# A change to a kernel

A Trainium2 kernel in raw Bass. Each change is traced through the code before it is run; then its result is given, and at the end why.

## The inputs

The reference program's inputs, by name, type and shape:

~~~text
x: float32 [8, 512, 256]
ctx_1024: float32 [8, 1024, 256]
L0_xattn_cos: float32 [1024, 32]
L0_xattn_sin: float32 [1024, 32]
L0_xattn_ln_lat_g: float32 [256]
L0_xattn_ln_lat_b: float32 [256]
L0_xattn_ln_ctx_g: float32 [256]
L0_xattn_ln_ctx_b: float32 [256]
L0_xattn_Wq: float32 [256, 1024]
L0_xattn_Wkv: float32 [256, 2048]
L0_xattn_Wo: float32 [1024, 256]
L0_xattn_bo: float32 [256]
L0_ffn_shared_up: float32 [1, 256, 1024]
L0_ffn_shared_down: float32 [1, 1024, 256]
L0_ffn_routed_up: float32 [8, 256, 1024]
L0_ffn_routed_down: float32 [8, 1024, 256]
L0_ffn_router_w: float32 [256, 8]
~~~

## The kernel

This version passes the check below. Parts that the changes do not touch are left out, as marked.

~~~python
from contextlib import ExitStack
import concourse.bass as bass
from concourse import mybir
F32 = mybir.dt.float32
F32R = mybir.dt.float32r
I32 = mybir.dt.int32
ALU = mybir.AluOpType
ACT = mybir.ActivationFunctionType
AX = mybir.AxisListType
P = 128
ZERO = 368
EPS = 1e-5
CLIP = 11.0
EXP_HI = 59874.141715197816
EXP_LO = 1.670170079024566e-05
class Shapes:
    def __init__(self, x, ctx, cos, Wq, routed_up):
        self.B, self.N, self.D = x.shape
        self.S = ctx.shape[1]
        self.HD = 2 * cos.shape[1]
        self.INNER = Wq.shape[1]
        self.PAIRS = self.INNER // P
# ... lines 23 to 29 left out
def prepare(nc, sh, x, ctx_in, cos, sin, lat_g, lat_b, ctx_g, ctx_b, Wq, Wkv, Wo, wpack, ctxT, latT, keep):
    KD, KT, QT, PAIRS, D, B = sh.KD, sh.KT, sh.QT, sh.PAIRS, sh.D, sh.B
    with ExitStack() as es:
        def sb(name, shape, dt=F32):
            return es.enter_context(nc.sbuf_tensor(name, shape, dt))
        def ps(name, shape, dt=F32):
            return es.enter_context(nc.psum_tensor(name, shape, dt))
        def sem(name):
            return es.enter_context(nc.semaphore(name))
# ... lines 39 to 45 left out
        T = [dict(
# ... lines 47 to 75 left out
        def rows(ap, b):
            return ap[b].rearrange("(p t) d -> p t d", p=P)
        @block.sync
        def _(sp):
# ... lines 80 to 82 left out
            with nc.allow_non_contiguous_dma(reason="four vectors of 256 values"):
                for n, ap in enumerate((ctx_g, ctx_b, lat_g, lat_b)):
                    sp.dma_start(gb[:, n], ap.rearrange("(k p) -> p k", p=P)).then_inc(s_tabin, 16)
            for n, ap in enumerate((cos, sin)):
                sp.dma_start(trig[:, n], ap.rearrange("(p t) d -> p t d", p=P)).then_inc(s_tabin, 16)
            w3 = w_raw[:].rearrange("p k (t n) -> p k t n", t=3)
            for n, ap in enumerate((Wkv[:, 0:sh.INNER], Wq, Wkv[:, sh.INNER:2 * sh.INNER])):
                sp.dma_start(w3[:, :, n], ap.rearrange("(k p) n -> p k n", p=P)).then_inc(s_w[n], 16)
            for i in range(2):
# ... lines 92 to 120 left out
        def _(pool):
# ... lines 122 to 131 left out
            with pool.Fori(0, B // 2) as h:
# ... lines 133 to 142 left out
                for i in range(2):
                    pool.wait_ge(s_cfull, 8 * h + 4 * i + 5)
                    pool.tensor_tensor(ctx_split[i][:, 1], T[i]["full"][:], ctx_split[i][:, 0].bitcast(F32),
                                       ALU.subtract).then_inc(s_clo[i], 1)
        @block.vector
        def _(v):
# ... lines 149 to 156 left out
            for t in range(3):
                for k in range(KD):
                    v.wait_ge(s_hi, t * KD + k + 1)
                    last = v.tensor_tensor(w_split[:, :, t, 1, k], w4[:, t, k],
                                           w_split[:, :, t, 0, k].bitcast(F32), ALU.subtract)
            last.then_inc(s_lo, 1)
            def stats(src, st, mv, ve, tiles, s_stat, s_var, at):
                for t in range(tiles):
                    last = v.bn_stats(st[:, t], src[:, t])
                last.then_inc(s_stat, 1)
                v.wait_ge(s_stat, 2 * at + 1)
                v.memset(ve[:], EPS)
                for t in range(tiles):
                    last = v.bn_aggr(mv[:, t], st[:, t])
                last.then_inc(s_stat, 1)
                v.wait_ge(s_stat, 2 * at + 2)
                v.tensor_tensor(ve[:], mv[:, :, 1], ve[:], ALU.add).then_inc(s_var, 1)
            def apply(dst, src, mv, r, tiles, s_norm):
                for t in range(tiles):
                    last = v.tensor_scalar(dst[:, t], src[:, t], mv[:, t, 0:1], r[:, t:t + 1], ALU.subtract, ALU.mult)
                last.then_inc(s_norm, 1)
            def low_x(h):
                for i in range(2):
                    v.wait_ge(s_xfull, 4 * h + 2 * i + 3)
                    v.tensor_tensor(lat_split[i][:, 1], T[i]["xfull"][:], lat_split[i][:, 0].bitcast(F32),
                                    ALU.subtract).then_inc(s_xlo, 1)
            def two(h):
                def stats_ctx(i):
                    v.wait_ge(s_cin[i], 16 * h + 16)
                    stats(T[i]["ctx"], T[i]["stats"], T[i]["mv"], T[i]["ve"], KT, s_cstat, s_cvar, 2 * h + i)
                def shift_ctx(i):
                    v.wait_ge(s_crstd, 2 * h + i + 1)
                    v.scalar_tensor_tensor(T[i]["shift"][:], T[i]["mv"][:, :, 0], -1.0, T[i]["r"][:], ALU.mult, ALU.mult).then_inc(s_cshift, 1)
                def stats_x(i):
                    v.wait_ge(s_xin[i], 16 * h + 16)
                    stats(T[i]["x"], T[i]["xstats"], T[i]["xmv"], T[i]["xve"], QT, s_xstat, s_xvar, 4 * h + i)
                def apply_x(i):
                    v.wait_ge(s_xrstd, 4 * h + i + 1)
                    apply(T[i]["xn"], T[i]["x"], T[i]["xmv"], T[i]["xr"], QT, s_xnorm)
# ... lines 196 to 243 left out
        def _(act):
            act.wait_ge(s_tabT, 1)
            for n, dst in enumerate((cosT, sinT)):
                for k in range(2):
                    last = act.activation(dst[:, 512 * k:512 * k + 512], tp[2 * n + k][:].rearrange("p a b -> p (a b)"), ACT.Copy)
            last.then_inc(s_tab, 1)
            act.sem_inc(s_cfull, 1)
            act.sem_inc(s_xfull, 1)
            for t in range(3):
                act.wait_ge(s_w[t], 16)
                for k in range(KD):
                    act.activation(w_split[:, :, t, 0, k], w4[:, t, k], ACT.Copy).then_inc(s_hi, 1)
            act.wait_ge(s_tabin, 16 * 6)
            def scale_shift(full, split, k, cols, src, n):
                how = dict(bias=gb[:, n + 1, k:k + 1], scale=gb[:, n, k:k + 1])
                act.activation(full[:, k, cols], src[:].rearrange("p a b -> p (a b)"), ACT.Identity, **how)
                return act.activation(split[:, 0, k, cols], src[:].rearrange("p a b -> p (a b)"), ACT.Identity, **how)
            with act.Fori(0, B // 2) as h:
                for i in range(2):
# ... lines 263 to 267 left out
                for i in range(2):
                    act.wait_ge(s_clo[i], h + 1)
                    act.wait_ge(s_cout[i], 16 * h + 16)
                    for k in range(KD):
                        for half in range(2):
                            act.wait_ge(s_ctr, 8 * h + 4 * i + 2 * k + half + 1)
                            scale_shift(T[i]["full"], ctx_split[i], k, slice(512 * half, 512 * half + 512),
                                        tp[2 * k + half], 0).then_inc(s_cfull, 1)
                for i in range(2):
                    act.wait_ge(s_xlo, 2 * h + 1)
                    act.wait_ge(s_xout[i], 16 * h + 16)
                    for k in range(KD):
                        act.wait_ge(s_xtr, 4 * h + 2 * i + k + 1)
                        scale_shift(T[i]["xfull"], lat_split[i], k, slice(0, sh.N), tp[4 + k], 2).then_inc(s_xfull, 1)
def attend(nc, sh, x, bo, router_w, wpack, ctxT, latT, start, xn_d, xnT, xs, keep):
    KD, KT, QT, PAIRS, D, B, N, S, HD, E = sh.KD, sh.KT, sh.QT, sh.PAIRS, sh.D, sh.B, sh.N, sh.S, sh.HD, sh.E
    with ExitStack() as es:
        def sb(name, shape, dt=F32):
            return es.enter_context(nc.sbuf_tensor(name, shape, dt))
        def ps(name, shape, dt=F32):
            return es.enter_context(nc.psum_tensor(name, shape, dt))
        def sem(name):
            return es.enter_context(nc.semaphore(name))
        ident, cosT, sinT, wo, ones, logits = (keep[n] for n in ("ident", "cosT", "sinT", "wo", "ones", "logits"))
        STEPS = KT
        PROBS = 4
        DUOS = PAIRS // 2
        VBANKS = KT // 2
        USES = [(("k", 0), ("k", 1), ("v", 0), ("v", 1), ("q", 0))] * PAIRS
        USE_STEP = [(0, 1, 2, 3, 5)] * PAIRS
        NORM = 3
        USES[NORM] += (("t", 0), ("t", 1))
        USE_STEP[NORM] = (0, 1, 2, 3, 4, 5, 6)
        FIRST = 2 * 3 + VBANKS
        BATCH_USES = sum(len(u) for u in USES) + 2
        assert BATCH_USES % 2 == 0
        def uses_before(b, p):
            return b * BATCH_USES + (FIRST + sum(len(u) for u in USES[:p]))
        def bank(p, i):
            return (FIRST + sum(len(u) for u in USES[:p]) + i) % 2
        w = [sb(f"w{i}", [P, 2, 2, KD, P], F32R) for i in range(2)]
        wv = sb("wv", [P, DUOS, 2, KD, 2 * P], F32R)
        HS = S // 2
        ctxs = [sb(f"ctxs{i}", [P, 2, KD, HS], F32R) for i in range(2)]
        lats = sb("lats", [P, 2, KD, N], F32R)
        kT = sb("kT", [P, S])
        kT_swap = sb("kT_swap", [P, S])
        k_rope = sb("k_rope", [P, S])
        k_split = sb("k_split", [P, 2, S], F32R)
        k_st = [sb(f"k_st{i}", [P, 2, S], F32R) for i in range(2)]
        v_nat = [sb(f"v_nat{i}", [P, KT, 2 * P]) for i in range(2)]
        qT = sb("qT", [P, N])
        q_split = sb("q_split", [P, 2, N], F32R)
        q_st = [sb(f"q_st{i}", [P, 2, 2, N], F32R) for i in range(2)]
        probs = [sb(f"probs{i}", [P, 2, N]) for i in range(PROBS)]
        p_sum = sb("p_sum", [P, 2, N])
        u_sb = sb("u_sb", [P, N])
        rden = sb("rden", [P, N])
        o = sb("o", [P, PAIRS, N])
        x_in = sb("x_in", [P, QT, D])
        x_out = sb("x_out", [P, QT, D])
        xn = sb("xn", [P, QT, D])
        xn_T = sb("xn_T", [P, KD, N])
# ... lines 331 to 334 left out
        bo_bc = sb("bo_bc", [P, D])
        scores = [ps(f"scores{i}", [P, 2, N]) for i in range(2)]
        pv_ps = ps("pv_ps", [P, N])
        den_ps = ps("den_ps", [P, N])
        proj = [ps(f"proj{i}", [P, N]) for i in range(2)]
        s_w = [sem(f"s_w1{i}") for i in range(2)]
        s_wv = sem("s_wv")
        s_ctx, s_lat = [sem(f"s_ctx{i}") for i in range(2)], sem("s_lat")
        s_xin = sem("s_xin")
        s_bo = sem("s_bo")
        s_proj = sem("s_proj")
        s_projout = sem("s_projout")
        s_swap = sem("s_swap")
        s_cos, s_sin = sem("s_cos"), sem("s_sin")
        s_rope = sem("s_rope")
        s_khi, s_klo = sem("s_khi"), sem("s_klo")
        s_kst = sem("s_kst")
        s_qhi, s_qlo = sem("s_qhi"), sem("s_qlo")
        s_qst = sem("s_qst")
        s_scores = sem("s_scores")
        s_exp = sem("s_exp")
        s_clip = sem("s_clip")
        s_pv = sem("s_pv")
        s_add = sem("s_add")
        s_u = sem("s_u")
        s_den = sem("s_den")
        s_rden = sem("s_rden")
        s_o = sem("s_o")
# ... lines 363 to 375 left out
        def batches(eng, slot, tail):
            with eng.Fori(0, B) as b:
                for p in range(PAIRS):
                    slot(b, p)
                tail(b)
        @block.sync
        def _(sp):
            def load_w(p, i):
                sp.dma_start(w[i][:].rearrange("p a b k n -> p (a b k n)").bitcast(F32),
                             wpack[p, :, 0:4 * KD * P]).then_inc(s_w[i], 16)
            def load_ctx(b, half):
                src = ctxT[b].rearrange("p (a k n) -> p a k n", a=2, k=KD)[:, :, :, HS * half:HS * half + HS]
                sp.dma_start(ctxs[half][:].bitcast(F32), src).then_inc(s_ctx[half], 16)
            def load_lat(b):
                sp.dma_start(lats[:].rearrange("p a k n -> p (a k n)").bitcast(F32), latT[b]).then_inc(s_lat, 16)
            def exchange():
                for q in range(4):
                    sp.dma_start(kT_swap[32 * q:32 * q + 32], kT[32 * (q ^ 1):32 * (q ^ 1) + 32]).then_inc(s_swap, 16)
            def stack_k(i):
                for head in range(2):
                    for part in range(2):
                        sp.dma_start(k_st[i][64 * part:64 * part + 64, head].bitcast(F32),
                                     k_split[64 * head:64 * head + 64, part].bitcast(F32)).then_inc(s_kst, 16)
            def stack_q(i):
                for head in range(2):
                    for twice in range(2):
                        sp.dma_start(q_st[i][64 * twice:64 * twice + 64, head].bitcast(F32),
                                     q_split[64 * head:64 * head + 64].bitcast(F32)).then_inc(s_qst, 16)
            load_w(0, 0)
            load_ctx(0, 0)
            load_ctx(0, 1)
            load_lat(0)
            load_w(1, 1)
            for p in range(PAIRS):
                half = slice(P * (p % 2), P * (p % 2) + P)
                sp.dma_start(wv[:, p // 2, :, :, half].bitcast(F32),
                             wpack[p, :, 4 * KD * P:].rearrange("p (a k n) -> p a k n", a=2, k=KD)).then_inc(s_wv, 16)
            with nc.allow_non_contiguous_dma(reason="one row to all partitions"):
                sp.dma_start(bo_bc[:], bo.rearrange("(a n) -> a n", a=1).broadcast_to((P, D))).then_inc(s_bo, 16)
                sp.dma_start(rw[:], router_w.rearrange("(k p) e -> p k e", p=P)).then_inc(s_rw, 16)
            sp.sem_inc(s_xnout, 16)
            sp.sem_inc(s_xnTout, 16)
            for i in range(2):
                sp.wait_ge(s_projout, 3 * i + 2)
                exchange()
                sp.wait_ge(s_proj, 3 * i + 3)
                load_w(2 + i, i)
                sp.wait_ge(s_qlo, i + 1)
                stack_q(i)
                sp.wait_ge(s_klo, i + 1)
                stack_k(i)
            def store_norm(to, n):
                sp.wait_ge(s_xn, n)
                sp.dma_start(xn_d[to].rearrange("(p t) d -> p t d", p=P), xn[:]).then_inc(s_xnout, 16)
                sp.wait_ge(s_start, n)
                sp.dma_start(start[to].rearrange("(p t) d -> p t d", p=P), x_out[:]).then_inc(s_out, 16)
            def store_parts(to, n):
                sp.wait_ge(s_xnlo, n)
                sp.dma_start(xnT[to], xn_split[:].rearrange("p a k n -> p (a k n)").bitcast(F32)).then_inc(s_xnTout, 16)
            def slot(b, p):
                sp.wait_ge(s_projout, uses_before(b, p) + 2)
                exchange()
                if p == PAIRS - 3:
                    load_ctx((b + 1) % B, 0)
                    sp.wait_ge(s_proj, uses_before(b, p) + 4)
                    load_ctx((b + 1) % B, 1)
                sp.wait_ge(s_proj, uses_before(b, p) + 5)
                load_w((p + 4) % PAIRS, p % 2)
                if p == PAIRS - 3:
                    load_lat((b + 1) % B)
                sp.wait_ge(s_klo, b * PAIRS + (p + 3))
                stack_k(p % 2)
                sp.wait_ge(s_qlo, b * PAIRS + (p + 3))
                stack_q(p % 2)
                if p == 0:
                    sp.dma_start(x_in[:], x[b].rearrange("(p t) d -> p t d", p=P)).then_inc(s_xin, 16)
                if p == NORM:
                    store_norm((b + (B - 1)) % B, b + 1)
                if p == NORM + 1:
                    store_parts((b + (B - 1)) % B, b + 1)
            batches(sp, slot, lambda b: None)
            store_norm(B - 1, B + 1)
            store_parts(B - 1, B + 1)
            sp.wait_ge(s_rw, 16)
            sp.wait_ge(s_out, 16 * (B + 1))
            sp.wait_ge(s_xnout, 16 * (B + 2))
            sp.wait_ge(s_xnTout, 16 * (B + 2))
            sp.wait_ge(s_lat, 16 * (B + 1))
            sp.wait_ge(s_kst, 64 * (B * PAIRS + 2))
            sp.wait_ge(s_qst, 64 * (B * PAIRS + 2))
            for i in range(2):
                sp.wait_ge(s_ctx[i], 16 * (B + 1))
                sp.wait_ge(s_w[i], 16 * (2 + B * PAIRS // 2))
        @block.gpsimd
        def _(pool):
            flat = xs.rearrange("r n d -> (r n d)").rearrange("(c p z) -> c p z", p=P, z=ZERO)
            PARTS = flat.shape[0] // B
            assert PARTS * B == flat.shape[0] and PARTS <= PAIRS
            pool.memset(neg_half[:], -0.5)
            pool.memset(x_out[:], 0.0).then_inc(s_zeroed, 1)
            pool.wait_ge(s_zeroed, 1)
            def rstd(n):
                pool.wait_ge(s_nvar, n)
                pool.tensor_tensor(n_rstd[:], n_var[:], neg_half[:], ALU.pow).then_inc(s_nrstd, 1)
            def low_norm(first):
                pool.wait_ge(s_projout, first + 2)
                pool.tensor_tensor(xn_split[:, 1], xn_T[:], xn_split[:, 0].bitcast(F32), ALU.subtract).then_inc(s_xnlo, 1)
            def times_sin():
                pool.tensor_tensor(kT_swap[:], kT_swap[:], sinT[:], ALU.mult).then_inc(s_sin, 1)
# ... lines 485 to 487 left out
            def slot(b, p):
                pool.wait_ge(s_swap, b * (64 * PAIRS) + 64 * (p + 3))
                times_sin()
                if p < PARTS:
                    pool.dma_start(flat[b * PARTS + p], keep["zero"][:]).then_inc(s_zero, 16)
                if p == NORM - 2:
                    rstd(b + 1)
                if p == NORM:
                    low_norm(uses_before(b, p) + 5)
# ... lines 497 to 501 left out
        def _(pe):
            pe.sem_inc(s_pv, PROBS)
            def products(out, stationary, moving):
                n = 0
                for k in range(KD):
                    for a, m in ((0, 0), (0, 1), (1, 0)):
                        last = pe.matmul(out, stationary(a, k), moving(m, k), start=n == 0, stop=n == 3 * KD - 1)
                        n += 1
                return last
            def project(i, to, which, rows):
                products(proj[to][:], lambda a, k: w[i][:, which, a, k],
                         lambda m, k: rows[:, m, k]).then_inc(s_proj, 1)
            def project_v(duo, vbank, to):
                for t in range(2):
                    tile = slice((2 * (vbank % 2) + t) * P, (2 * (vbank % 2) + t + 1) * P)
                    last = products(proj[to][:, 256 * t:256 * t + 256], lambda a, k: ctxs[vbank // 2][:, a, k, tile],
                                    lambda m, k: wv[:, duo, m, k])
                last.then_inc(s_proj, 1)
            def score(i, j):
                for head in range(2):
                    for part in range(2):
                        last = pe.matmul(scores[j % 2][:, head], k_st[i][:, head, j * P:(j + 1) * P],
                                         q_st[i][:, head, part], start=part == 0, stop=part == 1)
                last.then_inc(s_scores, 1)
            for half in range(2):
                pe.wait_ge(s_ctx[half], 16)
            pe.wait_ge(s_lat, 16)
            for i in range(2):
                pe.wait_ge(s_w[i], 16)
                for n in range(3):
                    if 3 * i + n >= 2:
                        pe.wait_ge(s_projout, 3 * i + n - 1)
                    project(i, (3 * i + n) % 2, n // 2, ctxs[n] if n < 2 else lats)
            pe.wait_ge(s_wv, 16 * PAIRS)
            for n in range(VBANKS):
                pe.wait_ge(s_projout, n + 5)
                project_v(0, n, n % 2)
            pe.wait_ge(s_kst, 64)
            pe.wait_ge(s_qst, 64)
            for j in range(2):
                score(0, j)
            pe.wait_ge(s_rw, 16)
            def transpose_norm(k, to, n):
                pe.wait_ge(s_xn, n)
                for t in range(QT):
                    last = pe.transpose(proj[to][:, t * P:(t + 1) * P], xn[:, t, k * P:(k + 1) * P], ident[:])
                last.then_inc(s_proj, 1)
            def route(ready, pairs_before):
                pe.wait_ge(s_projout, ready)
                pe.wait_ge(s_rden, pairs_before)
                for t in range(QT):
                    for k in range(KD):
                        last = pe.matmul(den_ps[:, t * E:(t + 1) * E], xn_T[:, k, t * P:(t + 1) * P], rw[:, k],
                                         start=k == 0, stop=k == KD - 1)
                last.then_inc(s_lg, 1)
            def slot(b, p):
                first = uses_before(b, p)
                def ahead(j):
                    pe.wait_ge(s_exp, b * (PAIRS * STEPS) + (p * STEPS + j + 1))
                    if j == STEPS - 2:
                        pe.wait_ge(s_kst, b * (64 * PAIRS) + 64 * (p + 2))
                        pe.wait_ge(s_qst, b * (64 * PAIRS) + 64 * (p + 2))
                    if j < STEPS - 2:
                        score(p % 2, j + 2)
                    else:
                        score((p + 1) % 2, j + 2 - STEPS)
                def projections(j):
                    if p == NORM + 1 and j == 4:
                        route(first, b * PAIRS + (p + 1))
                    if j not in USE_STEP[p]:
                        return
# ... lines 573 to 581 left out
                    if kind == "t":
                        transpose_norm(n, bank(p, i), b + 1)
                    elif kind == "v":
                        project_v((p // 2 + 1) % DUOS, 2 * (p % 2) + n, bank(p, i))
                    else:
                        project(p % 2, bank(p, i), 0 if kind == "k" else 1, ctxs[n] if kind == "k" else lats)
                def weigh(j):
                    pe.wait_ge(s_clip, b * (PAIRS * STEPS) + (p * STEPS + j + 1))
                    if j == 0:
                        pe.wait_ge(s_u, b * PAIRS + (p + 1))
                        pe.wait_ge(s_projout, first)
                    for head in range(2):
                        cols = P * (p % 2) + 64 * head
                        last = pe.matmul(pv_ps[64 * head:64 * head + 64], v_nat[p // 2 % 2][:, j, cols:cols + 64],
                                         probs[j % PROBS][:, head], start=j == 0, stop=j == STEPS - 1)
                    last.then_inc(s_pv, 1)
                for j in range(STEPS):
                    ahead(j)
                    projections(j)
                    weigh(j)
                pe.wait_ge(s_add, b * (PAIRS * STEPS) + (p * STEPS + STEPS + PROBS))
                pe.wait_ge(s_rden, b * PAIRS + (p + 1))
                if p == NORM + 1:
                    pe.wait_ge(s_lgout, b + 1)
                for head in range(2):
                    last = pe.matmul(den_ps[64 * head:64 * head + 64], ones[:], p_sum[:, head], start=True, stop=True)
                last.then_inc(s_den, 1)
            def tail(b):
                for i in range(2):
                    out = proj[bank(PAIRS, i)]
                    pe.wait_ge(s_projout, uses_before(b, PAIRS) + (i - 1))
                    for p in range(PAIRS):
                        if p == PAIRS - 1:
                            pe.wait_ge(s_o, b * PAIRS + (PAIRS + 1))
                        for t in range(2):
                            last = pe.matmul(out[:, 256 * t:256 * t + 256], o[:, p, (2 * i + t) * P:(2 * i + t + 1) * P],
                                             wo[:, p], start=p == 0 and t == 0, stop=p == PAIRS - 1, skip_group_check=True)
                    last.then_inc(s_proj, 1)
            batches(pe, slot, tail)
            for k in range(KD):
                pe.wait_ge(s_projout, uses_before(B, 0) + (k - 1))
                transpose_norm(k, bank(0, k), B + 1)
            route(uses_before(B, 0) + 2, B * PAIRS + 1)
        @block.scalar
        def _(act):
            act.sem_inc(s_u, 1)
            def exponentiate(j):
                act.activation(probs[j % PROBS][:], scores[j % 2][:], ACT.Exp, scale=float(HD) ** -0.5).then_inc(s_exp, 1)
            def copy_k(half, src):
                act.activation(kT[:, 512 * half:512 * half + 512], proj[src][:], ACT.Copy).then_inc(s_projout, 1)
            def copy_q(src):
                act.activation(q_split[:, 0], proj[src][:], ACT.Copy).then_inc(s_qhi, 1)
                act.activation(qT[:], proj[src][:], ACT.Copy).then_inc(s_projout, 1)
            def copy_v(i, vbank, src):
                act.activation(v_nat[i][:, 2 * vbank:2 * vbank + 2].rearrange("p t n -> p (t n)"),
                               proj[src][:], ACT.Copy).then_inc(s_projout, 1)
            for i in range(2):
                for n in range(3):
                    act.wait_ge(s_proj, 3 * i + n + 1)
                    if i == 1 and n == 0:
                        act.wait_ge(s_rope, 1)
                    if i == 1 and n == 2:
                        act.wait_ge(s_qst, 64)
                    if n < 2:
                        copy_k(n, (3 * i + n) % 2)
                    else:
                        copy_q((3 * i + n) % 2)
            for n in range(VBANKS):
                act.wait_ge(s_proj, n + 7)
                copy_v(0, n, n % 2)
            for j in range(2):
                act.wait_ge(s_scores, j + 1)
                exponentiate(j)
            def copy_norm(k, src):
                act.activation(xn_split[:, 0, k], proj[src][:], ACT.Copy)
                act.activation(xn_T[:, k], proj[src][:], ACT.Copy).then_inc(s_projout, 1)
            def copy_logits(to, n):
                act.wait_ge(s_lg, n)
                act.activation(logits[:, bass.ds(to * QT, QT)], den_ps[:, 0:QT * E].rearrange("p (t e) -> p t e", e=E),
                               ACT.Copy).then_inc(s_lgout, 1)
            def slot(b, p):
                first = uses_before(b, p)
                for j in range(STEPS):
                    g = p * STEPS + j + 2
                    act.wait_ge(s_scores, b * (PAIRS * STEPS) + (g + 1))
                    act.wait_ge(s_pv, b * (PAIRS * STEPS) + (g + 1))
                    act.wait_ge(s_add, b * (PAIRS * STEPS) + (g + 1))
                    exponentiate(g % STEPS)
                    if p == NORM + 1 and j == 4:
                        copy_logits((b + (B - 1)) % B, b + 1)
                    if j in USE_STEP[p]:
                        i = USE_STEP[p].index(j)
                        kind, n = USES[p][i]
                        act.wait_ge(s_proj, first + i + 1)
                        if kind == "k":
                            if n == 0:
                                act.wait_ge(s_rope, b * PAIRS + (p + 2))
                            copy_k(n, bank(p, i))
                        elif kind == "q":
                            act.wait_ge(s_qst, b * (64 * PAIRS) + 64 * (p + 2))
                            copy_q(bank(p, i))
                        elif kind == "t":
                            if n == 0:
                                act.wait_ge(s_xnTout, b * 16 + 16)
                            copy_norm(n, bank(p, i))
                        else:
                            if n == 0:
                                act.wait_ge(s_pv, b * (PAIRS * STEPS) + (p * STEPS + PROBS))
                            copy_v((p // 2 + 1) % 2, 2 * (p % 2) + n, bank(p, i))
                act.wait_ge(s_pv, b * (PAIRS * STEPS) + (p * STEPS + STEPS + PROBS))
                act.wait_ge(s_o, b * PAIRS + (p + 1))
                act.activation(u_sb[:], pv_ps[:], ACT.Copy).then_inc(s_u, 1)
            def tail(b):
                for i in range(2):
                    act.wait_ge(s_proj, uses_before(b, PAIRS) + (i + 1))
                    if i == 0:
                        act.wait_ge(s_out, b * 16 + 16)
                    act.activation(x_out[:, 2 * i:2 * i + 2].rearrange("p t d -> p (t d)"),
                                   proj[bank(PAIRS, i)][:], ACT.Copy).then_inc(s_projout, 1)
            batches(act, slot, tail)
            act.wait_ge(s_xnTout, 16 * (B + 1))
            for k in range(KD):
                act.wait_ge(s_proj, uses_before(B, 0) + k + 1)
                copy_norm(k, bank(0, k))
            copy_logits(B - 1, B + 1)
        @block.vector
        def _(v):
            v.sem_inc(s_add, PROBS)
            v.sem_inc(s_rden, 1)
            v.sem_inc(s_o, 1)
            def clip(j):
                pr = probs[j % PROBS][:]
                v.tensor_scalar(pr, pr, EXP_LO, EXP_HI, ALU.max, ALU.min).then_inc(s_clip, 1)
            def times_cos():
                v.tensor_tensor(k_rope[:], kT[:], cosT[:], ALU.mult).then_inc(s_cos, 1)
            def add_rope():
                v.tensor_tensor(k_rope[:], k_rope[:], kT_swap[:], ALU.add).then_inc(s_rope, 1)
            def high_k():
                v.tensor_copy(k_split[:, 0], k_rope[:]).then_inc(s_khi, 1)
            def low_k():
                v.tensor_tensor(k_split[:, 1], k_rope[:], k_split[:, 0].bitcast(F32), ALU.subtract).then_inc(s_klo, 1)
            def low_q():
                v.tensor_tensor(q_split[:, 1], qT[:], q_split[:, 0].bitcast(F32), ALU.subtract).then_inc(s_qlo, 1)
            for i in range(2):
                v.wait_ge(s_projout, 3 * i + 2)
                if i == 1:
                    v.wait_ge(s_klo, 1)
                times_cos()
                v.wait_ge(s_projout, 3 * i + 3)
                low_q()
                v.wait_ge(s_sin, i + 1)
                v.wait_ge(s_cos, i + 1)
                add_rope()
                v.wait_ge(s_rope, i + 1)
                if i == 1:
                    v.wait_ge(s_kst, 64)
                high_k()
                v.wait_ge(s_khi, i + 1)
                low_k()
            for j in range(2):
                v.wait_ge(s_exp, j + 1)
                clip(j)
            v.wait_ge(s_bo, 16)
            def norm_stats(m):
                for t in range(QT):
                    last = v.bn_stats(n_stats[:, t], x_out[:, t])
                last.then_inc(s_nstat, 1)
                v.wait_ge(s_nstat, 2 * m - 1)
                v.memset(n_var[:], EPS)
                for t in range(QT):
                    last = v.bn_aggr(n_mv[:, t], n_stats[:, t])
                last.then_inc(s_nstat, 1)
                v.wait_ge(s_nstat, 2 * m)
                v.tensor_tensor(n_var[:], n_mv[:, :, 1], n_var[:], ALU.add).then_inc(s_nvar, 1)
            def norm(m):
                v.wait_ge(s_nrstd, m)
                v.wait_ge(s_xnout, 16 * m)
                for t in range(QT):
                    last = v.tensor_scalar(xn[:, t], x_out[:, t], n_mv[:, t, 0:1], n_rstd[:, t:t + 1], ALU.subtract, ALU.mult)
                last.then_inc(s_xn, 1)
            def add_norm(m):
                v.wait_ge(s_xn, m)
                v.tensor_tensor(x_out[:], x_out[:], xn[:], ALU.add).then_inc(s_start, 1)
            v.wait_ge(s_zeroed, 1)
            def slot(b, p):
                first, n = uses_before(b, p), b * PAIRS
                def clip_ahead(j):
                    v.wait_ge(s_exp, b * (PAIRS * STEPS) + (p * STEPS + j + 3))
                    clip((j + 2) % STEPS)
                def add_up(j):
                    g = b * (PAIRS * STEPS) + (p * STEPS + j + 2)
                    v.wait_ge(s_clip, g)
                    if j == 0:
                        v.tensor_tensor(p_sum[:], probs[0][:], probs[1][:], ALU.add).then_inc(s_add, 2)
                    else:
                        v.wait_ge(s_add, g - 1 + PROBS)
                        v.tensor_tensor(p_sum[:], p_sum[:], probs[(j + 1) % PROBS][:], ALU.add).then_inc(s_add, 1)
                for j in range(STEPS):
                    if j < STEPS - 2:
                        clip_ahead(j)
                        add_up(j)
                    elif j == STEPS - 2:
                        add_up(j)
                        clip_ahead(j)
                    else:
                        clip_ahead(j)
                    if j == 2:
                        v.wait_ge(s_projout, first + 2)
                        times_cos()
                    elif j == 4:
                        v.wait_ge(s_sin, n + (p + 3))
                        v.wait_ge(s_cos, n + (p + 3))
                        add_rope()
                    elif j == 5:
                        v.wait_ge(s_rope, n + (p + 3))
                        v.wait_ge(s_kst, b * (64 * PAIRS) + 64 * (p + 2))
                        high_k()
                    elif j == 6:
                        v.wait_ge(s_khi, n + (p + 3))
                        low_k()
                        v.wait_ge(s_projout, first + 5)
                        low_q()
                    if p == NORM - 2 and j == 1:
                        norm_stats(b + 1)
                    if p == NORM - 1 and j == 1:
                        norm(b + 1)
                    if p == NORM - 1 and j == 3:
                        add_norm(b + 1)
                    if p == 1 and j == 5:
                        v.wait_ge(s_xin, b * 16 + 16)
                        v.tensor_tensor(x_in[:], x_in[:], bo_bc[:].unsqueeze(1).broadcast_to((P, QT, D)), ALU.add).then_inc(s_bias, 1)
# ... lines 813 to 819 left out
            def tail(b):
                v.wait_ge(s_projout, uses_before(b, PAIRS) + 2)
                v.wait_ge(s_bias, b + 1)
                v.tensor_tensor(x_out[:], x_out[:], x_in[:], ALU.add).then_inc(s_x1, 1)
# ... lines 824 to 828 left out
def experts(nc, sh, start, xn_d, xnT, xs, ys, shared_up, shared_down, routed_up, routed_down, out, ffn):
    KD, QT, D, B, N, E, F = sh.KD, sh.QT, sh.D, sh.B, sh.N, sh.E, sh.F
    FT = F // P
    NT = B * QT
    TILES = sh.TILES
    LATE = 2
    HEAD = B - LATE
    with ExitStack() as es:
        def sb(name, shape, dt=F32):
            return es.enter_context(nc.sbuf_tensor(name, shape, dt))
        def sem(name):
            return es.enter_context(nc.semaphore(name))
# ... lines 841 to 851 left out
        before = sb("before", [P, E, E])
# ... lines 853 to 872 left out
        def ps(name, shape):
            return es.enter_context(nc.psum_tensor(name, shape, F32))
        hp = [ps(f"hp{i}", [P, N]) for i in range(4)]
        yp = ps("yp", [P, QT, D])
        tp = [ps(f"ftp{k}", [P, QT, P]) for k in range(KD)]
        rank_ps = [bank[:].rearrange("p a b -> p (a b)")[:, 0:NT * E] for bank in tp]
        s_cc, s_const = sem("f_cc"), sem("f_const")
        s_accin = sem("f_accin")
# ... lines 881 to 885 left out
        STAGES = len(stage)
# ... lines 887 to 906 left out
        def _(sp):
            def load_raw(i, up_ap, down_ap):
                if up_ap is not None:
                    sp.dma_start(raw[i][0][:].rearrange("p (k f) -> p k f", k=KD), up_ap.rearrange("(k p) f -> p k f", p=P)).then_inc(s_raw[i], 16)
                if down_ap is not None:
                    sp.dma_start(raw[i][1][:].rearrange("p (c n) -> p c n", n=D), down_ap.rearrange("(c p) n -> p c n", p=P)).then_inc(s_raw[i], 16)
            def load_expert(r, i):
                if isinstance(r, int) and r >= TILES:
                    return load_raw(i, shared_up[0], shared_down[0])
                e = sp.value_load(tile_ei[0:1, bass.ds(r, 1)], min_val=0, max_val=E - 1)
                load_raw(i, routed_up[e], routed_down[e])
            def load_rows(r, i):
                src = xn_d[HEAD + r - TILES] if isinstance(r, int) and r >= TILES else xs[r]
                sp.dma_start(rows[i][:], src.rearrange("(p t) d -> p t d", p=P)).then_inc(s_rows[i], 16)
            def load_shared(b, i):
                sp.dma_start(xT[i][:].rearrange("p a k n -> p (a k n)").bitcast(F32), xnT[b]).then_inc(s_shT[i], 16)
# ... lines 923 to 942 left out
            def store(r):
                sp.wait_ge(s_y, HEAD + r + 1)
                sp.dma_start(ys[r].rearrange("(p t) d -> p t d", p=P), y_sb[:]).then_inc(s_yout, 16)
# ... lines 946 to 967 left out
        def _(pool):
# ... lines 969 to 981 left out
            for f in range(FT + 2):
                pool.wait_ge(s_hhi, f + 1)
                pool.tensor_tensor(hid_split[f % 4][:, 1], hid[f % 2][:], hid_split[f % 4][:, 0].bitcast(F32),
                                   ALU.subtract).then_inc(s_hlo, 1)
            for b in range(STAGES):
                pool.dma_start(stage[b][:], xn_d[b].rearrange("(p t) d -> p t d", p=P)).then_inc(s_stage[b], 16)
# ... lines 988 to 1027 left out
        def batch_of(T, r):
            if r is None:
                return T
            return HEAD + r - TILES if isinstance(r, int) and r >= TILES else None
        @block.tensor
        def _(pe):
            def rank_rows():
                pe.wait_ge(s_const, 1)
                pe.wait_ge(s_r, R_BOTH)
                for bank, m in zip(rank_ps, (tri, all_ones)):
                    last = pe.matmul(bank, m[:], both[:].rearrange("p t e -> p (t e)"), start=True, stop=True)
                last.then_inc(s_rm, 1)
            def up_product(u, wu, f, read):
                if not isinstance(read, int) or read > 0:
                    pe.wait_ge(s_hhi, read)
                n = 0
                for k in range(KD):
                    for wp, xp in ((0, 0), (0, 1), (1, 0)):
                        last = pe.matmul(hp[f % 4][:], up[wu][:, wp, k * F + f * P:k * F + (f + 1) * P], xT[u][:, xp, k],
                                         start=n == 0, stop=n == 3 * KD - 1)
                        n += 1
                last.then_inc(s_up, 1)
# ... lines 1050 to 1064 left out
            def transpose_rows(r, u, k):
                pe.wait_ge(s_rows[u], 16 * (k + 1))
                if not isinstance(r, int) or r > 0:
                    pe.wait_ge(s_xlo, r)
                for kd in range(KD):
                    for q in range(QT):
                        last = pe.transpose(tp[kd][:, q], rows[u][:, q, kd * P:(kd + 1) * P], ident[:])
                last.then_inc(s_tr, 1)
# ... lines 1073 to 1096 left out
        def _(act):
            act.wait_ge(s_r, R_MAXED)
            act.activation(probs[:], probs[:], ACT.Exp).then_inc(s_re, 1)
            def weight_chunk(u, wu, f):
                n, q = f // 4, f % 4
                act.activation((up, down)[n][wu][:, 0, 512 * q:512 * q + 512], raw[u][n][:, 512 * q:512 * q + 512],
                               ACT.Copy).then_inc(s_whi, 1)
            def hidden(g, f):
                act.wait_ge(s_up, g + 1)
                act.activation(hid[f % 2][:], hp[f % 4][:], ACT.Gelu)
                act.activation(hid_split[f % 4][:, 0], hp[f % 4][:], ACT.Gelu).then_inc(s_hhi, 1)
# ... lines 1108 to 1115 left out
            def body(T, u, r, nxt, n, k):
# ... lines 1117 to 1126 left out
                if batch_of(T, r) is None:
                    act.wait_ge(s_dn, FT * T + FT)
                    act.wait_ge(s_yout, 16 * r + 16)
                    act.activation(y_sb[:], yp[:], ACT.Copy).then_inc(s_y, 1)
            tiles(act, body)
        @block.vector
        def _(v):
            step = [0]
            def then(ins):
                step[0] += 1
                ins.then_inc(s_r, 1)
                v.wait_ge(s_r, step[0])
            def weight_chunk(u, wu, f, at):
                n, q = f // 4, f % 4
                v.wait_ge(s_whi, at + f + 1)
                dst = (up, down)[n][wu]
                v.tensor_tensor(dst[:, 1, 512 * q:512 * q + 512], raw[u][n][:, 512 * q:512 * q + 512],
                                dst[:, 0, 512 * q:512 * q + 512].bitcast(F32), ALU.subtract).then_inc(s_wlo, 1)
            def hidden(g, f):
                v.wait_ge(s_hhi, g + 1)
                v.tensor_tensor(hid_split[f % 4][:, 1], hid[f % 2][:], hid_split[f % 4][:, 0].bitcast(F32),
                                ALU.subtract).then_inc(s_hlo, 1)
            def over_e(ap):
                return ap.unsqueeze(2).broadcast_to((P, NT, E))
# ... lines 1151 to 1202 left out
            def split_rows(r, u, T, i):
                bank = tp[i % 2][:].rearrange("p a b -> p (a b)")
                if i == 0:
                    v.wait_ge(s_tr, r + 1)
                    v.wait_ge(s_up, FT * T)
                if i < 2:
                    v.tensor_copy(xT[u][:, 0, i], bank).then_inc(s_xhi, 1)
                    return
                v.wait_ge(s_xhi, 2 * r + 2)
                last = v.tensor_tensor(xT[u][:, 1, i - 2], bank, xT[u][:, 0, i - 2].bitcast(F32), ALU.subtract)
                if i == 3:
                    last.then_inc(s_xlo, 1)
            def combine(b):
                i = b % 2
                v.wait_ge(s_gat[i], 16 * 2 * QT * (b // 2 + 1))
                for n in range(2):
                    for t in range(QT):
                        q = b * QT + t
                        last = v.scalar_tensor_tensor(acc[:, q], gat[i][n][:, t], gate[n][:, q:q + 1], acc[:, q], ALU.mult, ALU.add)
                    if n == 0:
                        last.then_inc(s_half, 1)
                        v.wait_ge(s_half, b + 1)
                last.then_inc(s_comb, 1)
            COMBINE = ((TILES, 7), (TILES + 1, 3), (TILES + 1, 6))
            def body(T, u, r, nxt, n, k):
# ... lines 1228 to 1239 left out
                if b is not None:
                    v.wait_ge(s_dn, FT * T + FT)
                    part = acc[:, bass.ds(b * QT, QT)]
                    v.tensor_tensor(part, yp[:], part, ALU.add).then_inc(s_y, 1)
            tiles(v, body)
            v.wait_ge(s_y, B + TILES)
            for b in range(len(COMBINE), B):
                combine(b)
R_MAXED = 2
R_BOTH = 10
R_READ = 26
def build(nc, x, ctx_1024, cos, sin, lat_g, lat_b, ctx_g, ctx_b, Wq, Wkv, Wo, bo,
          shared_up, shared_down, routed_up, routed_down, router_w, out):
    sh = Shapes(x, ctx_1024, cos, Wq, routed_up)
    KD, PAIRS, B, N, D = sh.KD, sh.PAIRS, sh.B, sh.N, sh.D
    def dram(name, shape):
        return nc.dram_tensor(name, shape, F32, kind="Internal").ap()
# ... lines 1257 to 1264 left out
    with ExitStack() as es:
        def sb(name, shape, dt=F32):
            return es.enter_context(nc.sbuf_tensor(name, shape, dt))
        ident = sb("ident", [P, P])
        logits = sb("logits", [P, B * sh.QT, sh.E])
        with ExitStack() as es1:
            def sb1(name, shape, dt=F32):
                return es1.enter_context(nc.sbuf_tensor(name, shape, dt))
# ... lines 1273 to 1278 left out
_INS = ["x", "ctx_1024", "L0_xattn_cos", "L0_xattn_sin", "L0_xattn_ln_lat_g", "L0_xattn_ln_lat_b",
        "L0_xattn_ln_ctx_g", "L0_xattn_ln_ctx_b", "L0_xattn_Wq", "L0_xattn_Wkv", "L0_xattn_Wo", "L0_xattn_bo",
        "L0_ffn_shared_up", "L0_ffn_shared_down", "L0_ffn_routed_up", "L0_ffn_routed_down", "L0_ffn_router_w"]
def kernel(**inputs):
# ... lines 1283 to 1287 left out
    for name in _INS:
        a = np.ascontiguousarray(inputs[name])
        arrays[name] = a
        args.append(nc.dram_tensor(name, a.shape, mybir.dt.from_np(a.dtype), kind="ExternalInput").ap())
    out = nc.dram_tensor("out", inputs["x"].shape, F32, kind="ExternalOutput").ap()
# ... lines 1293 to 1295 left out
~~~

## The check

Each version is built for the chip and then run in the instruction-level simulator with its race detector on. The run must end, and the outputs must be finite and agree with the reference within bounds. A version can fail by a data race, a semaphore race, a deadlock, NaN or inf, wrong values, a read of memory that it has not written, or a refusal by the build. The simulator fills memory that was never written with NaN and refuses most reads of bytes that still belong to an earlier tile.

## Change 1, to the kernel above

~~~diff
--- before.py
+++ after.py
@@ -313,12 +313,10 @@
         kT = sb("kT", [P, S])
         kT_swap = sb("kT_swap", [P, S])
         k_rope = sb("k_rope", [P, S])
-        k_split = sb("k_split", [P, 2, S], F32R)
-        k_st = [sb(f"k_st{i}", [P, 2, S], F32R) for i in range(2)]
+        k_split = [sb(f"k_split{i}", [P, 2, S], F32R) for i in range(2)]
         v_nat = [sb(f"v_nat{i}", [P, KT, 2 * P]) for i in range(2)]
         qT = sb("qT", [P, N])
-        q_split = sb("q_split", [P, 2, N], F32R)
-        q_st = [sb(f"q_st{i}", [P, 2, 2, N], F32R) for i in range(2)]
+        q_split = [sb(f"q_split{i}", [P, 2, N], F32R) for i in range(2)]
         probs = [sb(f"probs{i}", [P, 2, N]) for i in range(PROBS)]
         p_sum = sb("p_sum", [P, 2, N])
         u_sb = sb("u_sb", [P, N])
@@ -348,9 +346,7 @@
         s_cos, s_sin = sem("s_cos"), sem("s_sin")
         s_rope = sem("s_rope")
         s_khi, s_klo = sem("s_khi"), sem("s_klo")
-        s_kst = sem("s_kst")
         s_qhi, s_qlo = sem("s_qhi"), sem("s_qlo")
-        s_qst = sem("s_qst")
         s_scores = sem("s_scores")
         s_exp = sem("s_exp")
         s_clip = sem("s_clip")
@@ -391,16 +387,6 @@
             def exchange():
                 for q in range(4):
                     sp.dma_start(kT_swap[32 * q:32 * q + 32], kT[32 * (q ^ 1):32 * (q ^ 1) + 32]).then_inc(s_swap, 16)
-            def stack_k(i):
-                for head in range(2):
-                    for part in range(2):
-                        sp.dma_start(k_st[i][64 * part:64 * part + 64, head].bitcast(F32),
-                                     k_split[64 * head:64 * head + 64, part].bitcast(F32)).then_inc(s_kst, 16)
-            def stack_q(i):
-                for head in range(2):
-                    for twice in range(2):
-                        sp.dma_start(q_st[i][64 * twice:64 * twice + 64, head].bitcast(F32),
-                                     q_split[64 * head:64 * head + 64].bitcast(F32)).then_inc(s_qst, 16)
             load_w(0, 0)
             load_ctx(0, 0)
             load_ctx(0, 1)
@@ -420,10 +406,6 @@
                 exchange()
                 sp.wait_ge(s_proj, 3 * i + 3)
                 load_w(2 + i, i)
-                sp.wait_ge(s_qlo, i + 1)
-                stack_q(i)
-                sp.wait_ge(s_klo, i + 1)
-                stack_k(i)
             def store_norm(to, n):
                 sp.wait_ge(s_xn, n)
                 sp.dma_start(xn_d[to].rearrange("(p t) d -> p t d", p=P), xn[:]).then_inc(s_xnout, 16)
@@ -443,10 +425,6 @@
                 load_w((p + 4) % PAIRS, p % 2)
                 if p == PAIRS - 3:
                     load_lat((b + 1) % B)
-                sp.wait_ge(s_klo, b * PAIRS + (p + 3))
-                stack_k(p % 2)
-                sp.wait_ge(s_qlo, b * PAIRS + (p + 3))
-                stack_q(p % 2)
                 if p == 0:
                     sp.dma_start(x_in[:], x[b].rearrange("(p t) d -> p t d", p=P)).then_inc(s_xin, 16)
                 if p == NORM:
@@ -461,8 +439,6 @@
             sp.wait_ge(s_xnout, 16 * (B + 2))
             sp.wait_ge(s_xnTout, 16 * (B + 2))
             sp.wait_ge(s_lat, 16 * (B + 1))
-            sp.wait_ge(s_kst, 64 * (B * PAIRS + 2))
-            sp.wait_ge(s_qst, 64 * (B * PAIRS + 2))
             for i in range(2):
                 sp.wait_ge(s_ctx[i], 16 * (B + 1))
                 sp.wait_ge(s_w[i], 16 * (2 + B * PAIRS // 2))
@@ -518,10 +494,11 @@
                                     lambda m, k: wv[:, duo, m, k])
                 last.then_inc(s_proj, 1)
             def score(i, j):
-                for head in range(2):
-                    for part in range(2):
-                        last = pe.matmul(scores[j % 2][:, head], k_st[i][:, head, j * P:(j + 1) * P],
-                                         q_st[i][:, head, part], start=part == 0, stop=part == 1)
+                for n, (a, m) in enumerate(((0, 0), (0, 1), (1, 0))):
+                    for head in range(2):
+                        own = slice(64 * head, 64 * head + 64)
+                        last = pe.matmul(scores[j % 2][:, head], k_split[i][own, a, j * P:(j + 1) * P],
+                                         q_split[i][own, m], start=n == 0, stop=n == 2)
                 last.then_inc(s_scores, 1)
             for half in range(2):
                 pe.wait_ge(s_ctx[half], 16)
@@ -536,8 +513,8 @@
             for n in range(VBANKS):
                 pe.wait_ge(s_projout, n + 5)
                 project_v(0, n, n % 2)
-            pe.wait_ge(s_kst, 64)
-            pe.wait_ge(s_qst, 64)
+            pe.wait_ge(s_klo, 1)
+            pe.wait_ge(s_qlo, 1)
             for j in range(2):
                 score(0, j)
             pe.wait_ge(s_rw, 16)
@@ -559,8 +536,8 @@
                 def ahead(j):
                     pe.wait_ge(s_exp, b * (PAIRS * STEPS) + (p * STEPS + j + 1))
                     if j == STEPS - 2:
-                        pe.wait_ge(s_kst, b * (64 * PAIRS) + 64 * (p + 2))
-                        pe.wait_ge(s_qst, b * (64 * PAIRS) + 64 * (p + 2))
+                        pe.wait_ge(s_klo, b * PAIRS + (p + 2))
+                        pe.wait_ge(s_qlo, b * PAIRS + (p + 2))
                     if j < STEPS - 2:
                         score(p % 2, j + 2)
                     else:
@@ -629,8 +606,8 @@
                 act.activation(probs[j % PROBS][:], scores[j % 2][:], ACT.Exp, scale=float(HD) ** -0.5).then_inc(s_exp, 1)
             def copy_k(half, src):
                 act.activation(kT[:, 512 * half:512 * half + 512], proj[src][:], ACT.Copy).then_inc(s_projout, 1)
-            def copy_q(src):
-                act.activation(q_split[:, 0], proj[src][:], ACT.Copy).then_inc(s_qhi, 1)
+            def copy_q(i, src):
+                act.activation(q_split[i][:, 0], proj[src][:], ACT.Copy).then_inc(s_qhi, 1)
                 act.activation(qT[:], proj[src][:], ACT.Copy).then_inc(s_projout, 1)
             def copy_v(i, vbank, src):
                 act.activation(v_nat[i][:, 2 * vbank:2 * vbank + 2].rearrange("p t n -> p (t n)"),
@@ -641,11 +618,11 @@
                     if i == 1 and n == 0:
                         act.wait_ge(s_rope, 1)
                     if i == 1 and n == 2:
-                        act.wait_ge(s_qst, 64)
+                        act.wait_ge(s_qlo, 1)
                     if n < 2:
                         copy_k(n, (3 * i + n) % 2)
                     else:
-                        copy_q((3 * i + n) % 2)
+                        copy_q(i, (3 * i + n) % 2)
             for n in range(VBANKS):
                 act.wait_ge(s_proj, n + 7)
                 copy_v(0, n, n % 2)
@@ -678,8 +655,9 @@
                                 act.wait_ge(s_rope, b * PAIRS + (p + 2))
                             copy_k(n, bank(p, i))
                         elif kind == "q":
-                            act.wait_ge(s_qst, b * (64 * PAIRS) + 64 * (p + 2))
-                            copy_q(bank(p, i))
+                            act.wait_ge(s_qlo, b * PAIRS + (p + 2))
+                            act.wait_ge(s_scores, b * (PAIRS * STEPS) + (p * STEPS + STEPS))
+                            copy_q(p % 2, bank(p, i))
                         elif kind == "t":
                             if n == 0:
                                 act.wait_ge(s_xnTout, b * 16 + 16)
@@ -716,28 +694,26 @@
                 v.tensor_tensor(k_rope[:], kT[:], cosT[:], ALU.mult).then_inc(s_cos, 1)
             def add_rope():
                 v.tensor_tensor(k_rope[:], k_rope[:], kT_swap[:], ALU.add).then_inc(s_rope, 1)
-            def high_k():
-                v.tensor_copy(k_split[:, 0], k_rope[:]).then_inc(s_khi, 1)
-            def low_k():
-                v.tensor_tensor(k_split[:, 1], k_rope[:], k_split[:, 0].bitcast(F32), ALU.subtract).then_inc(s_klo, 1)
-            def low_q():
-                v.tensor_tensor(q_split[:, 1], qT[:], q_split[:, 0].bitcast(F32), ALU.subtract).then_inc(s_qlo, 1)
+            def high_k(i):
+                v.tensor_copy(k_split[i][:, 0], k_rope[:]).then_inc(s_khi, 1)
+            def low_k(i):
+                v.tensor_tensor(k_split[i][:, 1], k_rope[:], k_split[i][:, 0].bitcast(F32), ALU.subtract).then_inc(s_klo, 1)
+            def low_q(i):
+                v.tensor_tensor(q_split[i][:, 1], qT[:], q_split[i][:, 0].bitcast(F32), ALU.subtract).then_inc(s_qlo, 1)
             for i in range(2):
                 v.wait_ge(s_projout, 3 * i + 2)
                 if i == 1:
                     v.wait_ge(s_klo, 1)
                 times_cos()
                 v.wait_ge(s_projout, 3 * i + 3)
-                low_q()
+                low_q(i)
                 v.wait_ge(s_sin, i + 1)
                 v.wait_ge(s_cos, i + 1)
                 add_rope()
                 v.wait_ge(s_rope, i + 1)
-                if i == 1:
-                    v.wait_ge(s_kst, 64)
-                high_k()
+                high_k(i)
                 v.wait_ge(s_khi, i + 1)
-                low_k()
+                low_k(i)
             for j in range(2):
                 v.wait_ge(s_exp, j + 1)
                 clip(j)
@@ -794,13 +770,13 @@
                         add_rope()
                     elif j == 5:
                         v.wait_ge(s_rope, n + (p + 3))
-                        v.wait_ge(s_kst, b * (64 * PAIRS) + 64 * (p + 2))
-                        high_k()
+                        v.wait_ge(s_scores, b * (PAIRS * STEPS) + (p * STEPS + STEPS))
+                        high_k(p % 2)
                     elif j == 6:
                         v.wait_ge(s_khi, n + (p + 3))
-                        low_k()
+                        low_k(p % 2)
                         v.wait_ge(s_projout, first + 5)
-                        low_q()
+                        low_q(p % 2)
                     if p == NORM - 2 and j == 1:
                         norm_stats(b + 1)
                     if p == NORM - 1 and j == 1:
~~~

### Trace

1. The diff, in its order.
- SBUF: `k_split` and `q_split` become pairs; `k_st` and `q_st` go.
- Semaphores: `s_kst` and `s_qst` go.
- Sync: `stack_k` and `stack_q` go, with their calls in the prologue and slots, their `s_klo`/`s_qlo` waits and the two final waits.
- Tensor: `score` makes three 64-row products per head instead of two 128-row products; its readiness waits become `s_klo`/`s_qlo`.
- Scalar: `copy_q(i, src)` writes `q_split[i]`, waiting on `s_qlo` and `s_scores`.
- Vector: `high_k`, `low_k` and `low_q` take a slot; `high_k` waits on `s_scores`, and the prologue wait on `s_kst` goes.

2. Space and shapes. Per partition, with S=1024 and N=512, k took 8 KiB + 2·8 KiB and now takes 2·8 KiB. q took 4 KiB + 2·8 KiB and now takes 2·4 KiB. SBUF use falls. `scores[i]` is [128,2,512] fp32, so each head owns one 2 KiB bank. PSUM is unchanged: 4 + 1 + 1 + 2 = 8 banks.

3. Is the new matmul legal? Stationary `k_split[i][own, a, j*P:(j+1)*P]` is [64,128] and moving `q_split[i][own, m]` is [64,512]; both start at partition 0 or 64. The Trainium skill's tensor-engine page lists start partitions 0/32/64/96 for row tiles. Both tensors are F32R, and their producers (`tensor_copy`, `tensor_tensor`, `activation`) write through F32R views. Output is [128,512], one bank.

4. Do the two heads, now on different row tiles, collide in a bank? The PSUM page forbids different row tiles in one bank at once. Rows 0–63 go only to `scores[..][:, 0]` and rows 64–127 only to `[:, 1]`, which are separate banks. The interleaved groups each `start` at n=0 in their own bank, so neither clears the other's bits. `s_scores` rides on head 1, n=2, the last matmul issued, and matmuls complete in program order.

5. Values. The old stack gave (hi+lo)·q_hi + (hi+lo)·q_lo. The new one gives hi·hi, hi·lo and lo·hi for the same 64 rows of each head. Only lo·lo is dropped, a product of two rounding remainders, and `products` already uses this three-term form. The error is far below the main term.

6. Are the operands ready for each score? Prologue production raises `s_klo` and `s_qlo` to 1 and 2; slot p raises them to 8b+p+3 (taking PAIRS as 8 for numbers). Pair 0 needs count 1: `pe.wait_ge(s_klo, 1)`. In slot p, `ahead(6)` turns to pair p+1, which is production p+2: `b * PAIRS + (p + 2)` matches. `low_k` waits for `s_khi`, and `low_q` waits for `s_projout`, raised by Scalar's activation after the one writing q's high half in a strict FIFO. Thus both halves are covered. At the batch edge PAIRS is even (`DUOS = PAIRS // 2`), so `(p + 1) % 2` returns to slot 0.

7. Can a new k or q overwrite one still being read? Slot p writes index p%2, last read by the score for j=7 of pair p, issued in `ahead(5)`. The score count is then 2+8p+6 = 8p+8. `high_k` waits for `p * STEPS + STEPS`, the same number, and so does `copy_q`. For p=0 that is 8; for p=7 it is 64, plus the batch term. The low halves follow the high halves. `k_split[1]` and `q_split[1]` in the prologue are first writes. `qT` is shared: `act.wait_ge(s_qlo, b * PAIRS + (p + 2))` makes slot p-1's `low_q` finish first, and in the prologue `s_qlo >= 1` does the same.

8. Do these waits close a cycle? On Vector, `clip_ahead(5)` waits `s_exp >= 8p+8`, which already follows score 8p+8, so the wait in j=5 adds nothing. For ordinary slots q is copied at j=5, where Scalar has waited `s_scores >= 8p+8` for its exponential. In slot NORM=3, however, `USE_STEP` places q at j=4. Scalar then has raised `s_exp` to 8p+7 and waits for score 8p+8. Tensor issues that in `ahead(5)`, needing `s_exp >= 8p+6`, which is met; before it, `weigh(4)` needs clip 8p+5, done in Vector's `clip_ahead(2)`. That comes before Vector's waits of j=2. The printed part of Tensor's path needs nothing from Scalar beyond this copy. Part of `projections` is left out; its printed partner wait `s_proj first+5` is raised before `ahead(5)`. No cycle appears.

9. Removed Sync waits: `kT_swap`. Slot p's `exchange()` rewrites it, while `add_rope` of slot p-1 reads it. The old `s_klo` wait covered this. What remains is `s_projout >= first + 2`. Scalar's `copy_k(0)` in that slot waits `s_rope >= b*PAIRS + p + 2`, and the count after slot p-1 is exactly that. So `add_rope` precedes `copy_k`, which precedes the exchange. In the prologue i=1, `act.wait_ge(s_rope, 1)` precedes projout 5. `s_swap` counts do not mix, since `s_rope` follows `s_sin`, which follows Pool's wait for the full count.

10. Removed Sync waits: `x_in`. At p=0 Sync reloads it; Vector's `tail(b-1)` reads it in `x_out += x_in`. The old `s_klo >= b*PAIRS + 3` placed the load after that tail. Does anything still? Sync waits `s_proj >= first + 5`, the q projection at Tensor's j=5 of slot 0. By then Tensor has passed `weigh(4)`, waiting for clip base+5. Clips already made before slot 0 stand at base+2, so that count needs Vector's slot-0 `clip_ahead(2)`, issued after the tail on Vector's strict FIFO. The load remains ordered. `s_xin` counts one load per batch and Vector waits for each in slot 1.

11. Other Sync work that now starts sooner. `load_w` waits `s_proj first+5`, past the last k and q reads of `w[p%2]`. `load_lat` follows that same wait; `load_ctx` keeps its own. `store_norm` waits `s_xn` and `s_start`; `store_parts` waits `s_xnlo`. Their completions are awaited by Vector (`s_xnout`) and Scalar (`s_xnTout`, `s_out`). The s_w and s_lat waits of Tensor's slots fall in left-out lines and are untouched.

12. `k_rope`: `times_cos` of slot p overwrites what `low_k` of slot p-1 reads. Vector's `add_up` waits on `s_clip` from `clip_ahead(7)`, a later instruction than `low_k`, so that read is finished. The prologue keeps `v.wait_ge(s_klo, 1)`.

13. Weighing. No printed line gives a fault. The riskiest new accesses are the `x_in` reload, closed by `sp.wait_ge(s_proj, uses_before(b, p) + 5)` through the slot-0 clips, and `copy_q` at j=4 in slot NORM, closed by its `s_scores` wait for 8p+8, which makes no cycle because `ahead(5)` needs only `s_exp` 8p+6. The forecast is a pass; residual risk lies in left-out lines and the 64-row F32R operands.

Verdict before the run: it passes the check (chance of passing: 86 in 100).

### Result

The version passed the check. It also gave the right result on a Trainium2 chip.

## Why change 1 passed

A near version failed with a data race:

~~~text
RaceCondition: Single-core race (core 0)
WRITE(q_split1) without proper synchronization with prior op READ(q_split1) which is PE instruction #715, but this WRITE is only synchronized with PE instructions through #708.
Prior Instruction I-1872 :  PE Matmult out=[dt.float32@scores1_set:[[1024, 128], [1, 512]]] in=[dt.float32r@q_split1_set:[[1024, 64], [1, 512]], dt.float32r@k_split1_set+1920:[[2048, 64], [1, 128]]] start_tensor_calc=False stop_tensor_calc=True tile_size=(64, 128) tile_position=(0, 0) 
[cut]
~~~

From that version to this one:

~~~diff
--- before.py
+++ after.py
@@ -657,4 +657,5 @@
                         elif kind == "q":
                             act.wait_ge(s_qlo, b * PAIRS + (p + 2))
+                            act.wait_ge(s_scores, b * (PAIRS * STEPS) + (p * STEPS + STEPS))
                             copy_q(p % 2, bank(p, i))
                         elif kind == "t":
~~~

The weak point is slot `NORM`, which is 3. `USE_STEP[NORM] = (0, 1, 2, 3, 4, 5, 6)` puts the q use at j=4; other slots put it at j=5. At j=4 Scalar's loop has waited only for score count 8p+7 (STEPS=8). The last score of the pair is count 8p+8, issued in `ahead(5)`, after `projections(4)`. So neither that wait nor `s_proj` covers it, and `copy_q(p % 2, ...)` would overwrite `q_split[1]` while that score may still read it.

The added wait, `p * STEPS + STEPS`, is exactly 8p+8. At j=5 the loop's own wait already gives 8p+8, so the line matters only in slot `NORM`.

The near version differs by that one line. Its message names `scores1`, `q_split1` and `k_split1+1920`; 1920 is 1024 + 7·128, the low half at j=7. That fits pair 3's last score; the message does not print the pair, so this is likely. The unsynchronized pair of accesses is stated by the message; the counts come from the code.

No deadlock follows, because `ahead(5)` needs `s_exp` of only 8p+6, and 8p+7 is already raised.

The trace in hindsight. Step 7 decided it, by matching `copy_q`'s wait to score 8p+8; step 8 found the j=4 case and showed that the wait closes no cycle. Step 7 did not say that the printed wait is indispensable only in slot `NORM`; the near run shows that the wait is needed, and the counts show that only this slot needs it.

None of them is false. The counts 8p+8, 8p+7, 8p+6 and 8p+5 recount correctly.

The result settles the doubt about 64-row F32R operands: built, simulated and right on a chip. Steps 8 and 11 touched left-out lines of `projections`; step 6 took PAIRS as 8 for its numbers.

To carry over. When a staging copy is removed and the producer writes the matmul operand directly, count the last read against the overwrite in every slot. A slot with a different schedule, here q at j=4 instead of 5, can lose an ordering that the others get for free.
